# A change to a kernel

A Trainium2 kernel in raw Bass. Each change is traced through the code before it is run; then its result is given, and at the end why.

## The inputs

From the reference program:

~~~python
kernel_name = 'mk_early_fusion_d1_tok_img768_r4_c4f79b'
~~~

The reference program's inputs, by name, type and shape:

~~~text
x: float32 [4, 3, 96, 96]
txt: float32 [4, 512, 192]
L0_tok_curve: int32 [256, 2]
L0_tok_proj_w: float32 [192, 3]
L0_tok_proj_b: float32 [192]
L0_attn_Wq: float32 [192, 768]
L0_attn_Wk: float32 [192, 768]
L0_attn_Wv: float32 [192, 384]
L0_attn_Wg: float32 [192, 384]
L0_attn_Wo: float32 [384, 192]
L0_attn_gn_weight: float32 [384]
L0_attn_gn_bias: float32 [384]
L0_ffn_P: float32 [8, 192, 16]
L0_ffn_C: float32 [8, 64, 16]
L0_ffn_W1: float32 [8, 64, 16, 32]
L0_ffn_b1: float32 [8, 64, 32]
L0_ffn_W2: float32 [8, 64, 32, 16]
L0_ffn_b2: float32 [8, 64, 16]
L0_ffn_G1: float32 [128, 64]
L0_ffn_g1b: float32 [64]
L0_ffn_G2: float32 [64, 192]
L0_ffn_g2b: float32 [192]
~~~

## The kernel

This version passes the check below. Parts that the changes do not touch are left out, as marked.

~~~python
from contextlib import ExitStack
import concourse.bass as bass
from concourse import mybir
F32 = mybir.dt.float32
BF16 = mybir.dt.bfloat16
I32 = mybir.dt.int32
ALU = mybir.AluOpType
ACT = mybir.ActivationFunctionType
AXX = mybir.AxisListType.X
P = 128
B, CIN, IMG = 4, 3, 96
NPATCH, TXT, D = 256, 512, 192
# ... lines 13 to 15 left out
TILES = B * CH
PAIRS = TILES // 2
# ... lines 18 to 21 left out
S, R, M, TOPK, HID, GH = 8, 16, 64, 4, 32, 64
BLK = 512
NBLK = B * T // BLK
NIT = NBLK * 4
# ... lines 26 to 28 left out
GROUPS = NIT * 8
JBANK, PBANK, TBANK, WBANK, YBANK = 2, 3, 4, 5, 7
# ... lines 31 to 35 left out
def fused_layer(nc, t):
# ... lines 37 to 42 left out
    with ExitStack() as ctx:
# ... lines 44 to 50 left out
        ident = sb("ident", [P, P])
# ... lines 52 to 60 left out
        cblk = sb("cblk", [P, S * M])
# ... lines 62 to 77 left out
        with ExitStack() as region:
# ... lines 79 to 87 left out
            zp2 = alloc(region, "zp2", [P, 3, BLK], BF16)
# ... lines 89 to 140 left out
            xim = t1q[0:IMG, :, :, :].rearrange("p h a n -> p (h a n)")[:, 0:B * CIN * IMG]
            picked = pT[:, :, :, :].rearrange("p a h d -> p (a h d)")[:, 0:B * CIN * IMG]
        with ExitStack() as region:
            w1st = alloc(region, "w1st", [P, S, M * HID], BF16)
            ring = alloc(region, "ring", [P, RING, BLK])
            wbc = alloc(region, "wbc", [P, 4, 2, BLK])
            wT_odd = alloc(region, "wT_odd", [P, 4, BLK])
            w2cur = alloc(region, "w2cur", [P, 8, 4, 32])
            b2w = alloc(region, "b2w", [P, S, 32])
            sel = alloc(region, "sel", [P, 2, P], BF16)
            zq = (ring[:, 8:13, :].rearrange("p a n -> p (a n)").bitcast(BF16)[:, 0:9 * BLK]
                  .rearrange("p (b k n) -> p b k n", b=3, k=3))
        gap_x = ctx.enter_context(nc.sbuf_tensor("region_x", [P, 24352], F32))
        del gap_a, gap_b, gap_x
        ps = ctx.enter_context(nc.psum_tensor("ps", [P, 8 * 512], F32))
        def bank(n, a=0, b=512, p0=0, p1=P):
            return ps[p0:p1, n * 512 + a:n * 512 + b]
        block = ctx.enter_context(nc.Block())
        names = ("zeroed ld_img ld_text ld_row ld_col ld_wblk ld_q ld_k ld_vg ld_rope0 ld_rope1 ld_small ld_osc fill_set ld_mid ld_late ld_final ld_bias ld_sel ld_w1 ld_scr0 ld_scr1 st_w1 st_z hot seen picked_s pix_t pixt_s img image "
                 "st1 st2 ln_var ln_std ln_done xn_d xn_t xn_e "
                 "q_full k_full v_full g_full rq rk sq mq aq ak v_out g_out turned kept sc m st_full st_out flipped flip_s at_full o_out dchain "
                 "gn_in gn_m gn_dev gn_v gn_var gn_std gn_done yn yn_dve h_b yg_e yg_o yg_t wo_s res "
                 "x2_d x2_t x2_e z_s z_e z_hi z_r z_mid z_lo b_hi b_r b_mid "
                 "w_stored r_stored zst_ld wst_ld spread0 spread1 spread2 spread3 w2_lo w2_hi s_full s_copied t_full wT_done "
                 "t_top t_mr p_dist e_done n_done p_em p_w hi_done r_done mid_done lo_done "
                 "duo_full duo_gelu duo_w duo_done two_full two_gelu two_done tri_full tri_gelu tri_done "
                 "second_done y_kept u_full u_done o_full "
                 "ready w1_lo fin_h stored").split()
        s = {n: sem(n) for n in names}
        lent = "t_mr p_dist p_w lo_done p_em n_done".split()
        def sums_before(k):
            return 2 * (k - k // CH)
        def flips(k):
            return k < CH - 1
        def attention_over(eng):
            eng.wait_ge(s["o_out"], TILES)
            eng.wait_ge(s["g_out"], TILES)
            eng.wait_ge(s["st_out"], sums_before(PAIRS))
        def gates_of(tile):
            blk, col = divmod(tile, 4)
            return (wT_odd if blk % 2 else wT_even)[:, :, col * P:col * P + P]
        def z_parts_of(blk):
            return zp2[:, :, :] if blk == 2 else zp[:, :, :]
        def dist_of(tile):
            return dist2[:, tile % 2, :] if tile >= LEAD else dist[:, :]
# ... lines 186 to 191 stand in the diff
        def outs(a, b, step=1):
            half = a // HALF
            return (oT_a, oT_b)[half][:, a - half * HALF:b - half * HALF:step, :, :]
        def gated(a, b):
            half = a // HALF
            return (gate_a, gate_b)[half][:, a - half * HALF:b - half * HALF, :, :]
        def place(g):
            i, n = divmod(g, 8)
            return i, n, i // 4, (i // 2) % 2, i % 2
        def load_w1(eng, a):
            lo = 4 * a
            what = "ld_scr1" if a else "ld_scr0"
            for n, k in enumerate((0, 1, 0, 2, 0, 1)):
                eng.dma_start(w1st[R * n:R * n + R, lo:lo + 4, :],
                              w1_parts[k, 4 * a * R:4 * a * R + 4 * R, :]
                              .rearrange("(s r) n -> r s n", r=R)).then_inc(s[what], 16)
            for k in range(3):
                eng.dma_start(w1st[96 + k:97 + k, lo:lo + 4, :],
                              b1_parts[k, 64 * a:64 * a + 64, :]
                              .rearrange("(o s a) n -> o s (a n)", o=1, s=4)).then_inc(s[what], 16)
        @block.sync
        def _(sp):
            sp.dma_start(xim.rearrange("p (n x) -> p n x", x=IMG),
                         t["x"].rearrange("b c y x -> y (b c) x")).then_inc(s["ld_img"], 16)
            sp.dma_start(curve_bc[:, :, :], _bcast(t["curve"], IMG)).then_inc(s["ld_row"], 16)
            sp.dma_start(iota_p[:, :], t["iota_p"]).then_inc(s["ld_row"], 16)
            sp.dma_start(curve_n[:, :, :], t["curve"].rearrange("(n p) c -> p n c", p=P)).then_inc(s["ld_col"], 16)
            sp.dma_start(iota_x[:, :], t["iota_x"]).then_inc(s["ld_col"], 16)
            sp.dma_start(ident[:, :], t["ident"]).then_inc(s["ld_wblk"], 16)
            sp.dma_start(wblk[:, :], t["wblk"]).then_inc(s["ld_wblk"], 16)
# ... lines 222 to 225 left out
            for b in range(B):
                first = 12 * (b // 2) + 4 + b % 2
                sp.dma_start(h[:, first:first + 7:2, :],
                             t["txt"][b].rearrange("(c p) e -> p c e", p=P)).then_inc(s["ld_text"], 16)
            load_wcat("ld_q", 0, QK)
            sp.dma_start(rope[:, 0:2, :, :], t["rope"][:, 0:2, :, :]).then_inc(s["ld_rope0"], 16)
            load_wcat("ld_k", QK, 2 * QK)
            sp.dma_start(vscale[:, :, :], t["vscale"]).then_inc(s["ld_small"], 16)
            sp.dma_start(causal[:, :], t["causal"]).then_inc(s["ld_small"], 16)
            sp.dma_start(halves[:, :], t["halves"]).then_inc(s["ld_small"], 16)
            load_wcat("ld_vg", 2 * QK, 2 * QK + 2 * HV)
            sp.dma_start(oscale[:, :, :, :], t["oscale"]).then_inc(s["ld_osc"], 16)
            sp.dma_start(rope[:, 2:CH, :, :], t["rope"][:, 2:CH, :, :]).then_inc(s["ld_rope1"], 16)
            for dst, src in ((gnw[:, :], t["gnw"]), (gnb[:, :], t["gnb"]),
                             (wo[:, :, :], t["wo"].rearrange("(c p) e -> p c e", p=P)),
                             (pw[:, 0, :], t["pw"][0:P, :]), (pw[0:D2, 1, :], t["pw"][P:D, :]),
                             (cblk[:, :], t["cblk"])):
                sp.dma_start(dst, src).then_inc(s["ld_mid"], 16)
            sp.dma_start(w1f[:, :], t["w1"]).then_inc(s["ld_w1"], 16)
            sp.dma_start(b1f[:, :], t["b1"]).then_inc(s["ld_w1"], 16)
            sp.dma_start(w_parts[:, :, :, :, :, 3, :].rearrange("a j t r m n -> (a j t r m) n").bitcast(F32),
                         t["zeros"].to_broadcast([S * M // 2, B * T // 2])).then_inc(s["zeroed"], 16)
            sp.wait_ge(s["w1_lo"], 1)
            for k in range(3):
                sp.dma_start(w1_parts[k], w1p[:, k, :]).then_inc(s["st_w1"], 16)
                sp.dma_start(b1_parts[k], b1p[:, k, :]).then_inc(s["st_w1"], 16)
            def store_z(blk):
                sp.wait_ge(s["z_lo"], blk + 1)
                sp.dma_start(z_parts[:, :, blk * BLK:blk * BLK + BLK].rearrange("k p n -> p k n"),
                             z_parts_of(blk)).then_inc(s["st_z"], 16)
            def store_rows(tile):
                sp.wait_ge(s["wT_done"], tile + 1)
                blk, col = divmod(tile, 4)
                for jj in range(2):
                    sp.dma_start(w_rows[:, :, blk, jj, col * P:col * P + P].rearrange("a m n -> m a n"),
                                 gates_of(tile)[M * jj:M * jj + M, 1:4:2, :]).then_inc(s["r_stored"], 16)
            def store_gates(tile):
                sp.wait_ge(s["lo_done"], LENT + tile + 1)
                for k in range(3):
                    sp.dma_start(w_parts[:, :, :, :, :, k, tile * P:tile * P + P].rearrange("g j t r m n -> (j t r m) g n"),
                                 wp_of(tile)[:, k, :, :]).then_inc(s["w_stored"], 16)
            def load_z(m):
# ... lines 268 to 270 left out
                if a == 0:
                    sp.wait_ge(s["st_z"], 16 * blk + 16)
# ... lines 273 to 276 left out
            def load_gates(i):
                _, _, blk, a, kt = place(8 * i)
                sp.wait_ge(s["w_stored"], 48 * min(TILES, 4 * blk + 4))
# ... lines 280 to 295 left out
                    sp.wait_ge(s["tri_done"], g - 3)
                m = 32 * kt + 4 * n
                sp.dma_start(wbc[:, g % 4, :, :].rearrange("p j n -> p (j n)"),
                             w_rows[a, m:m + 4, blk, :, :].rearrange("m j n -> m (j n)")
                             .rearrange("(o m) n -> o m n", o=1).to_broadcast([HID, 4, 2 * BLK])).then_inc(s[f"spread{g % 4}"], 16)
            def store_out(blk):
                sp.wait_ge(s["fin_h"], 2 * blk + 2)
                for x in range(2):
                    sp.dma_start(out[2 * (blk // 3) + x, (blk % 3) * 2 * P:(blk % 3) * 2 * P + 2 * P, :]
                                 .rearrange("(k p) e -> p k e", p=P),
                                 h[:, blk * 4 + x:blk * 4 + 4:2, :]).then_inc(s["stored"], 16)
            store_rows(0)
            store_gates(0)
            store_rows(1)
            store_gates(1)
            def load_ones(m):
                sp.dma_start(zst[96:99, m, :, :].rearrange("p b n -> p (b n)").bitcast(F32),
                             t["ones"][:, 1024 * m:1024 * m + 1024]).then_inc(s["ld_late"], 16)
            store_z(0)
            sp.wait_ge(s["st_w1"], 96)
# ... lines 316 to 333 stand in the diff
            sp.wait_ge(s["st_z"], 16)
            load_z(0)
# ... lines 336 to 349 stand in the diff
                if n == 2 and i + 1 < NIT and (i + 1) % 4 != 0:
                    load_gates(i + 1)
                if n == 4 and i + 1 < NIT and (i + 1) % 4 == 0:
                    load_gates(i + 1)
                if n == 3 and i % 2 == 0 and i + 2 < NIT:
                    load_z(i // 2 + 1)
                if n == 5 and i % 4 == 1 and i > 1:
                    store_out(i // 4 - 1)
                if n in (1, 2) and i == 0:
                    store_z(n)
                if n >= 3 and i == 1:
                    dst, src = finals[n - 3]
                    sp.dma_start(dst, src).then_inc(s["ld_final"], 16)
                if n == 0 and i == 2:
                    sp.dma_start(g2b[:, :], t["g2"][GH:GH + 1, :].to_broadcast([P, D])).then_inc(s["ld_bias"], 16)
# ... lines 365 to 368 left out
                if i % 2 == 0 and n == 7 and tile < TILES:
                    store_rows(tile - 1)
                if i % 2 == 1 and tile <= TILES:
                    if n == 0:
                        store_gates(tile - 2)
                    if n == 1:
                        store_rows(tile - 1)
                    if n == 2:
                        store_gates(tile - 1)
# ... lines 378 to 380 left out
        def _(pe):
            def keep_warm(n, to):
                for _ in range(n):
                    pe.matmul(bank(to), vn[:, 0, 0:2, :].rearrange("p e v -> p (e v)"),
                              vn[:, :, :, :].rearrange("p a e v -> p (a e v)")[:, 0:512], start=True, stop=True)
            pe.wait_ge(s["fill_set"], 1)
            keep_warm(3, 7)
            pe.wait_ge(s["ld_img"], 16)
            pe.wait_ge(s["hot"], 1)
            for n in range(2):
# ... lines 391 to 393 left out
                mm.then_inc(s["seen"], 1)
            def turn_pix(n):
                pe.wait_ge(s["picked_s"], n + 1)
                pe.transpose(bank(6 + n, 0, P, 0, B * CIN + 1), pix[:, n, :], ident[:, :]).then_inc(s["pix_t"], 1)
            def image(n, k):
                pe.wait_ge(s["pixt_s"], n + 1)
                pe.matmul(bank(2 * n + k, 0, 384), pixT[:, n, :], wblk[:, 384 * k:384 * k + 384],
                          start=True, stop=True).then_inc(s["img"], 1)
            keep_warm(2, 7)
            pe.wait_ge(s["ld_wblk"], 16 * 2)
            turn_pix(0)
            image(0, 0)
            turn_pix(1)
            image(1, 0)
            image(0, 1)
            image(1, 1)
            keep_warm(2, 4)
            def xn_turn(k):
                pe.wait_ge(s["xn_d"], k + 1)
                for n in range(4):
                    mm = pe.transpose(bank(7, n * P, n * P + P), xn[:, n, :], ident[:, :])
                mm.then_inc(s["xn_t"], 1)
            def whole(to, k, x, col, n):
                for a in range(0, n, 512):
                    w = min(512, n - a)
                    pe.matmul(bank(to + a // 512, 0, w), xnT[:, k % 2, x, :], wcat[:, 0, col + a:col + a + w],
                              start=True, stop=False)
            def rest(to, step, k, col, n):
                for a in range(0, n, 512):
                    w = min(512, n - a)
                    for x in range(2):
                        mm = pe.matmul(bank(to + step * x + a // 512, 0, w), xnT[D2 * x:D2 * x + D2, k % 2, 2 + x, :],
# ... lines 426 to 447 left out
            def keys(k):
                if k == 0:
                    pe.wait_ge(s["ld_k"], 16 * 3)
# ... lines 451 to 457 left out
            def values(k):
                if k == 0:
                    pe.wait_ge(s["ld_vg"], 16 * 3)
# ... lines 461 to 478 left out
            def turn(k, x):
# ... lines 480 to 487 left out
                for e in range(H):
                    col = 4 * 512 + (x * H + e) * P
                    mm = pe.transpose(ps[:, col:col + P], t1k[:, x, e, :], ident[:, :])
# ... lines 491 to 507 left out
            def turn_state(k):
                pe.wait_ge(s["st_out"], 2 * k + 2)
                pe.wait_ge(s["xn_e"], k + 3)
                for x in range(2):
                    v = state[:, 0, x, :, :].rearrange("p h v -> p (h v)")
                    for g in range(VP):
                        mm = pe.transpose(bank(7 - x, g * P, g * P + P), v[:, g * P:g * P + P], ident[:, :])
# ... lines 515 to 525 left out
            def outputs(k, x):
                pe.wait_ge(s["m"], 2 * k + x + 1)
                if k % CH:
                    pe.wait_ge(s["st_out"], sums_before(k))
                if 0 < k < CH:
                    pe.wait_ge(s["flip_s"], 2 * k)
                for g in range(VP):
                    for part in range(2 if k % CH else 1):
                        for e in range(2):
                            o = bank(4 + x, g * P, g * P + P, e * DV, e * DV + DV)
                            if part == 0:
                                mm = pe.matmul(o, vn[:, x, 2 * g + e, :], pT[:, x, 2 * g + e, :], start=True,
                                               stop=(k % CH == 0))
                            else:
                                mm = pe.matmul(o, state[:, 1 if k < CH else k % 2, x, 2 * g + e, :], qT[:, (2 * g + e) // 3, (2 * g + e) % 3 * 2 + x, :],
                                               start=False, stop=True)
                mm.then_inc(s["at_full"], 1)
            def gn_mean(bb, to):
                pe.wait_ge(s["ld_small"], 16 * 3)
                pe.wait_ge(s["gn_in"], bb + 1)
                pe.matmul(bank(to, 0, 12), halves[:, :], gmv[:, 2 * bb:2 * bb + 2, :, :].rearrange("p b g k -> p (b g k)"),
                          start=True, stop=True).then_inc(s["gn_m"], 1)
            def gn_spread(bb, to):
                pe.wait_ge(s["gn_dev"], bb + 1)
                pe.matmul(bank(to, 0, 6), halves[:, :], gtmp[:, 1, :, :].rearrange("p b g -> p (b g)"),
                          start=True, stop=True).then_inc(s["gn_v"], 1)
            def wo_pair(k, to):
                if k >= PAIRS // 2:
                    pe.wait_ge(s["yg_t"], k - PAIRS // 2 + 1)
                elif k % 2:
                    pe.wait_ge(s["yg_o"], k // 2 + 1)
                else:
                    pe.wait_ge(s["yg_e"], k // 2 + 1)
                v = outs(2 * k, 2 * k + 2)
                for x in range(2):
                    for g in range(VP):
                        mm = pe.matmul(bank(to, x * D, x * D + D), v[:, x, g, :], wo[:, g, :], start=(g == 0),
                                       stop=(g == VP - 1))
                mm.then_inc(s["wo_s"], 1)
            def turn_x2(k, to):
                pe.wait_ge(s["x2_d"], k + 1)
                for x in range(2):
                    n = 2 * (k % 2) + x
                    pe.transpose(bank(to, x * P, x * P + P), x2[:, n, 0:P], ident[:, :])
                    mm = pe.transpose(bank(to, 256 + x * P, 256 + x * P + P, 0, D2), x2[:, n, P:D], ident[:, :])
                mm.then_inc(s["x2_t"], 1)
            def project_z(blk, to):
                pe.wait_ge(s["x2_e"], 2 * blk + 2)
                pe.matmul(bank(to), pw[:, 0, :], x2T[:, 0, :], start=True, stop=False)
                pe.matmul(bank(to), pw[0:D2, 1, :], x2T[0:D2, 1, :], start=False, stop=True).then_inc(s["z_s"], 1)
            def scores(tile, to):
                mm = pe.matmul(bank(to), zT[:, tile * P:tile * P + P], cblk[:, :], start=True, stop=True)
                mm.then_inc(s["s_full"], 1)
            def turn_gates(tile, to):
                pe.wait_ge(s["p_w"], LENT + tile + 1)
                for g in range(4):
                    mm = pe.transpose(bank(to, g * P, g * P + P),
                                      wn[:, 2 * g:2 * g + 2, :].rearrange("p s m -> p (s m)"), ident[:, :])
                mm.then_inc(s["t_full"], 1)
            xn_turn(0)
            pe.wait_ge(s["image"], 4)
            pe.wait_ge(s["ld_q"], 16 * 3)
            for k in range(PAIRS):
# ... lines 589 to 594 left out
                if k == 11:
                    pe.wait_ge(s["res"], 5)
                    turn_gates(1, 7)
# ... lines 598 to 609 left out
                if k == 11:
                    pe.wait_ge(s["wT_done"], 2)
# ... lines 612 to 619 left out
                if k == 7:
                    gn_spread(0, 7)
                if k == 8:
                    pe.wait_ge(s["ld_mid"], 16 * 6)
                    wo_pair(0, 7)
                if k == 9:
                    project_z(0, 7)
                if k == 10:
                    pe.wait_ge(s["s_copied"], 2)
                    wo_pair(3, 7)
                if k == 11:
                    pe.wait_ge(s["s_copied"], 3)
                    wo_pair(5, 7)
                if last:
# ... lines 634 to 636 left out
                    outputs(p, 0)
                    outputs(p, 1)
                if k == 8:
                    pe.wait_ge(s["res"], 1)
                    wo_pair(1, 7)
# ... lines 642 to 644 left out
                if k == 10:
                    pe.wait_ge(s["res"], 4)
                    turn_gates(0, 7)
                values(k)
                if k + 1 < PAIRS:
                    if k == 7:
                        pe.wait_ge(s["gn_var"], 1)
                    if k == 8:
                        pe.wait_ge(s["res"], 2)
                    if k == 9:
                        pe.wait_ge(s["s_copied"], 1)
                    if k == 10:
                        pe.wait_ge(s["wT_done"], 1)
                    xn_turn(k + 1)
                gates(k)
                if k == 9:
                    pe.wait_ge(s["xn_e"], 11)
                    wo_pair(2, 7)
                if k == 10:
                    pe.wait_ge(s["xn_e"], 12)
                    wo_pair(4, 7)
# ... lines 666 to 674 stand in the diff
            turn_gates(2, 1)
            pe.wait_ge(s["res"], 6)
# ... lines 677 to 698 stand in the diff
            scores(LEAD, PBANK)
            pe.wait_ge(s["wT_done"], 4)
            wo_pair(9, 1)
            pe.wait_ge(s["res"], 7)
            wo_pair(10, 4)
            pe.wait_ge(s["res"], 8)
            wo_pair(11, 5)
# ... lines 706 to 712 stand in the diff
                to = (0, 1, JBANK, TBANK)[j]
                col = kt * (32 * HID) + n * P
                return pe.matmul(bank(to), w1st[0:99, 4 * a + j, col:col + P], zst[0:99, (i // 2) % 2, j, :],
                                 start=True, stop=True)
            def duo_firsts(g):
                if g % 16 == 0:
# ... lines 719 to 724 stand in the diff
                first(g, 1).then_inc(s["duo_full"], 1)
            def tri_first(g):
                if g > 0:
                    pe.wait_ge(s["tri_gelu"], g)
                else:
                    pe.wait_ge(s["res"], PAIRS - 1)
                first(g, 3).then_inc(s["tri_full"], 1)
            def two_first(g):
                if g > 0:
                    pe.wait_ge(s["two_done"], g)
                first(g, 2).then_inc(s["two_full"], 1)
            def duo_gates(g):
                i, n, blk, a, kt = place(g)
                if n == 0:
                    pe.wait_ge(s["wst_ld"], 48 * (i + 1))
                if g > 0:
                    pe.wait_ge(s["duo_done"], g)
                else:
                    pe.wait_ge(s["res"], PAIRS)
# ... lines 744 to 748 left out
            def second(g):
# ... lines 750 to 754 left out
                if n == 0 and kt == 0:
                    pe.wait_ge(s["wT_done"], 4 * blk + 4)
# ... lines 757 to 770 left out
            def first_final(blk, to):
                if blk == 0:
                    pe.wait_ge(s["ld_final"], 16 * 5)
                pe.wait_ge(s["y_kept"], 2 * blk + 2)
                for a in range(2):
                    for half in range(2):
                        mm = pe.matmul(bank(to, 0, 2 * P, GH * half, GH * half + GH), g1[:, a, :],
# ... lines 778 to 780 left out
            def second_final(blk, half, to):
# ... lines 782 to 784 left out
                for n in range(2):
                    mm = pe.matmul(bank(to, n * D, n * D + D), uT[GH * half:GH * half + GH, n * P:n * P + P],
# ... lines 787 to 792 left out
            for g in range(GROUPS):
                i, n = divmod(g, 8)
                tile = i + LEAD
                if i in (4, 8, 12):
                    later = i // 4 + 2
                    if n == 0:
                        pe.wait_ge(s["wT_done"], tile - 1)
                        pe.wait_ge(s["s_copied"], tile + 1)
                        turn_x2(2 * later, PBANK)
                    if n == 1:
                        pe.wait_ge(s["x2_e"], 2 * later + 1)
                        turn_x2(2 * later + 1, PBANK)
                    if n == 2:
                        project_z(later, PBANK)
                    if n == 4:
                        pe.wait_ge(s["z_e"], later + 1)
                if n == 4 and tile + 1 < TILES:
# ... lines 810 to 815 stand in the diff
                    tri_first(g + 1)
                if i % 2 == 0 and tile < TILES:
                    if n == 5:
                        pe.wait_ge(s["s_copied"], min(TILES, tile + 2))
                        turn_gates(tile - 1, PBANK)
                    if n == 7:
                        pe.wait_ge(s["wT_done"], tile)
                        turn_gates(tile, PBANK)
                if g >= 2 and g % 16 != 2:
                    second(g - 2)
                if i % 4 == 1 and i > 1:
                    if n == 0:
                        pe.wait_ge(s["wT_done"], min(TILES, tile))
                        first_final(i // 4 - 1, PBANK)
                    if n == 2:
                        second_final(i // 4 - 1, 0, PBANK)
                    if n == 3:
                        second_final(i // 4 - 1, 1, PBANK)
                if g + 1 < GROUPS:
# ... lines 835 to 838 left out
            second(GROUPS - 2)
            second(GROUPS - 1)
            first_final(NBLK - 1, PBANK)
            pe.wait_ge(s["duo_done"], GROUPS)
# ... lines 843 to 845 left out
        def _(act):
            act.wait_ge(s["fill_set"], 1)
            act.activation(act_carrier[:, :], act_carrier[:, :], ACT.Sqrt)
            def pix_out(n):
                act.wait_ge(s["pix_t"], n + 1)
                act.copy(pixT[:, n, :], bank(6 + n, 0, P, 0, B * CIN + 1)).then_inc(s["pixt_s"], 1)
            def image_out(m, n, k):
                act.wait_ge(s["img"], m)
                act.copy(h[:, 12 * k + 2 * n:12 * k + 2 * n + 2, :],
                         bank(2 * n + k, 0, 384).rearrange("p (b e) -> p b e", b=2)).then_inc(s["image"], 1)
# ... lines 856 to 905 left out
                for x in range(2):
                    tile = 2 * k + x
                    mm = act.activation(x2[:, 2 * (k % 2) + x, :], h[:, tile, :], ACT.Identity,
                                        bias=shift[:, tile:tile + 1], scale=rstd[:, tile:tile + 1])
                mm.then_inc(s["x2_d"], 1)
            def x2_out(k, at):
                act.wait_ge(s["x2_t"], k + 1)
                if k > 1:
                    act.wait_ge(s["z_s"], k // 2)
                col = (k % 2) * 2 * P
                act.copy(x2T[:, 0, col:col + 2 * P], bank(at, 0, 2 * P))
                act.copy(x2T[0:D2, 1, col:col + 2 * P], bank(at, 2 * P, 4 * P, 0, D2)).then_inc(s["x2_e"], 1)
            def z_out(blk, at):
                act.wait_ge(s["z_s"], blk + 1)
# ... lines 920 to 925 stand in the diff
            def z_mid(blk):
                act.wait_ge(s["z_r"], blk + 1)
                act.copy(z_parts_of(blk)[:, 1, :], zr[:, :]).then_inc(s["z_mid"], 1)
            def copy_scores(tile, at):
                act.wait_ge(s["s_full"], tile + 1)
                act.wait_ge(s["t_mr"], LENT + tile)
                act.wait_ge(s["p_dist"], LENT + tile)
                act.copy(sc[:, :, 0:M], bank(at).rearrange("p (s m) -> p s m", m=M)).then_inc(s["s_copied"], 1)
            def exps(tile):
                act.wait_ge(s["p_dist"], LENT + tile + 1)
                act.activation(dist[:, :], dist[:, :], ACT.Exp).then_inc(s["e_done"], 1)
            def pair_exps(tile):
                act.wait_ge(s["p_dist"], LENT + tile + 1)
                if tile == LEAD:
# ... lines 940 to 943 left out
            def keep_gates(tile, at):
                act.wait_ge(s["t_full"], tile + 1)
                if tile >= 8:
                    act.wait_ge(s["r_stored"], 32 * (tile - 7))
                    act.wait_ge(s["lo_done"], LENT + tile - 7)
                act.copy(gates_of(tile), bank(at).rearrange("p (g n) -> p g n", g=4)).then_inc(s["wT_done"], 1)
# ... lines 950 to 952 left out
            act.activation(act_carrier[:, :], ident[:, 0:1], ACT.Silu)
            for k in range(PAIRS):
# ... lines 955 to 963 left out
                if k == 11:
                    keep_gates(1, 7)
# ... lines 966 to 969 left out
                if k == 1:
                    act.wait_ge(s["ld_w1"], 32)
# ... lines 972 to 987 left out
                if k == 10:
# ... lines 989 to 991 left out
                    keep_gates(0, 7)
# ... lines 993 to 997 left out
                if k + 1 < PAIRS:
                    xn_out(k + 1)
                if k == 6:
                    act.wait_ge(s["st_w1"], 96)
                for x in range(2):
                    act.wait_ge(s["g_full"], k + 1)
                    act.activation(gated(2 * k + x, 2 * k + x + 1).rearrange("p o g n -> p (o g n)"), bank(2 + x, 0, 384),
                                   ACT.Silu).then_inc(s["g_out"], 1)
                if k == 8:
                    ln_root(3, 0, 4)
            keep(PAIRS - 1, 0)
            copy_scores(3, 0)
            keep(PAIRS - 1, 1)
            exps(3)
            ln_root(4, 4, 12)
# ... lines 1013 to 1021 stand in the diff
            z_out(1, 7)
            x2_out(4, 2)
            x2_out(5, 3)
            normed(1, 1)
            copy_scores(4, 0)
            z_out(2, 7)
            z_high(1)
            z_high(2)
            act.activation(act_carrier[:, :], ident[:, 0:1], ACT.Gelu_apprx_tanh)
            z_mid(1)
            copy_scores(LEAD, PBANK)
            z_mid(2)
            def keep_y(m):
                act.wait_ge(s["second_done"], 16 * m + 16)
# ... lines 1036 to 1038 left out
            def final_gelu(blk, at):
                act.wait_ge(s["u_full"], blk + 1)
                if blk == 0:
                    act.wait_ge(s["ld_final"], 16 * 5)
# ... lines 1043 to 1046 left out
            for g in range(GROUPS):
# ... lines 1048 to 1053 left out
                if i % 2 == 0 and n == 6 and tile < TILES:
                    keep_gates(tile - 1, PBANK)
                if i % 2 == 1 and n == 0 and tile <= TILES:
                    keep_gates(tile - 1, PBANK)
# ... lines 1058 to 1063 left out
                if i in (4, 8, 12):
                    later = i // 4 + 2
                    if n == 0:
                        x2_out(2 * later, PBANK)
                    if n == 1:
                        x2_out(2 * later + 1, PBANK)
                    if n == 2:
                        z_out(later, PBANK)
# ... lines 1072 to 1074 left out
                if n == 1 and i % 4 == 1 and i > 1:
                    final_gelu(i // 4 - 1, PBANK)
# ... lines 1077 to 1080 left out
                if n == 4 and tile + 1 < TILES:
                    copy_scores(tile + 1, PBANK)
            keep_y(2 * NBLK - 1)
            final_gelu(NBLK - 1, PBANK)
        @block.vector
        def _(dve):
# ... lines 1087 to 1092 left out
            dve.wait_ge(s["ld_row"], 16 * 2)
            dve.tensor_scalar(row_hot[:, :], curve_bc[:, :, 1], iota_p[0:IMG, 0:1], None, ALU.is_equal).then_inc(s["hot"], 1)
            dve.wait_ge(s["ld_col"], 16 * 2)
# ... lines 1096 to 1099 left out
            for n in range(2):
                dve.wait_ge(s["seen"], n + 1)
# ... lines 1102 to 1105 left out
                dve.tensor_reduce(pix[:, n, 0:B * CIN], picked.rearrange("p (n x) -> p n x", x=IMG), AXX,
                                  ALU.add).then_inc(s["picked_s"], 1)
                dve.wait_ge(s["picked_s"], n + 1)
# ... lines 1109 to 1112 left out
            dve.wait_ge(s["ld_text"], 64)
            tile_stats(texts[0:6])
            dve.wait_ge(s["image"], 2)
            tile_stats(range(4))
            def variances(a, b):
                st = stats[:, a:b, :]
                l0, l1, l2 = lns[:, 0, a:b], lns[:, 1, a:b], lns[:, 2, a:b]
                link(dve.tensor_tensor(l0, st[:, :, 1], st[:, :, 4], ALU.add))
                link(dve.tensor_scalar(mean[:, a:b], l0, 0.5, None, ALU.mult))
                link(dve.tensor_tensor(l1, st[:, :, 1], st[:, :, 4], ALU.subtract))
                link(dve.tensor_tensor(l0, l1, l1, ALU.mult))
                link(dve.tensor_tensor(l1, st[:, :, 2], st[:, :, 5], ALU.add))
                link(dve.tensor_scalar(l1, l1, 1.0 / D, EPS, ALU.mult, ALU.add))
                dve.scalar_tensor_tensor(l2, l0, 0.25, l1, ALU.mult, ALU.add).then_inc(s["ln_var"], 1)
# ... lines 1127 to 1129 left out
            def shifts(n, a, b):
                inverses(n, a, b)
                dve.scalar_tensor_tensor(shift[:, a:b], mean[:, a:b], -1.0, rstd[:, a:b], ALU.mult,
                                         ALU.mult).then_inc(s["ln_done"], 1)
            dve.wait_ge(s["st1"], 10)
            variances(0, 4)
# ... lines 1136 to 1147 left out
            dve.wait_ge(s["image"], 4)
# ... lines 1149 to 1151 left out
            variances(4, TILES)
            inverses(2, 4, TILES)
            dve.wait_ge(s["ld_rope0"], 16)
            def rotate_queries(k, x):
# ... lines 1156 to 1160 left out
                if k == 2 and x == 1:
                    dve.wait_ge(s["ld_rope1"], 16)
# ... lines 1163 to 1178 left out
            def values(k, x):
                dve.wait_ge(s["v_full"], k + 1)
                if k == 0:
                    dve.wait_ge(s["ld_small"], 16 * 3)
# ... lines 1183 to 1219 left out
            def mask(k, x):
                dve.wait_ge(s["sc"], 2 * k + 2)
                if k > 0:
                    dve.wait_ge(s["at_full"], 2 * (k - 1) + x + 1)
                col = 4 * 512 + x * QK
                dve.tensor_tensor(pT[:, x, :, :], ps[:, col:col + QK].rearrange("p (h n) -> p h n", n=P),
                                  _mid(causal[:, :], H), ALU.mult).then_inc(s["m"], 1)
            def outputs(k, x):
                dve.wait_ge(s["at_full"], 2 * k + x + 1)
                if k == 0:
                    dve.wait_ge(s["ld_osc"], 16)
                dve.tensor_tensor(outs(2 * k + x, 2 * k + x + 1).rearrange("p o g n -> p (o g n)"), bank(4 + x, 0, HV),
                                  oscale[:, k % CH, :, :].rearrange("p g n -> p (g n)"), ALU.mult).then_inc(s["o_out"], 1)
# ... lines 1233 to 1256 left out
            def gn_scale(bb):
                dve.wait_ge(s["gn_std"], bb + 1)
                dve.wait_ge(s["ld_mid"], 16 * 6)
# ... lines 1260 to 1264 left out
            def gate_mul(k):
# ... lines 1266 to 1271 left out
                if k < PAIRS // 2:
# ... lines 1273 to 1288 left out
            def row_stats(k):
                dve.wait_ge(s["res"], k + 1)
                dve.bn_stats(stats[:, 2 * k, :], h[:, 2 * k, :])
                dve.bn_stats(stats[:, 2 * k + 1, :], h[:, 2 * k + 1, :]).then_inc(s["st2"], 1)
# ... lines 1293 to 1338 left out
            for k in range(PAIRS):
                p = k - 1
                last = p >= 0
                if k + 1 < PAIRS:
                    xn_make(k + 1)
                if k == 9:
                    shifts(3, 0, 4)
# ... lines 1346 to 1352 left out
                if last:
                    mask(p, 0)
                    mask(p, 1)
# ... lines 1356 to 1386 left out
                if last:
                    outputs(p, 0)
                    if p % CH < CH - 1:
                        add_sums(p, 0)
                    outputs(p, 1)
# ... lines 1392 to 1397 left out
                if k == 6:
                    dve.wait_ge(s["st_w1"], 96)
# ... lines 1400 to 1402 left out
                if k == 6:
                    gn_aggr(0)
                if k == 7:
                    gn_scale(0)
                if k == 8:
                    row_stats(0)
                    row_stats(1)
                    dve.wait_ge(s["st2"], 2)
                    variances(0, 4)
                if k == 9:
                    dve.wait_ge(s["wo_s"], 2)
                    dve.memset(sc[:, :, M:M + 4], FILLER)
                    largest(0, 0, S)
                if k == 11:
# ... lines 1417 to 1432 stand in the diff
            gn_aggr(1)
            gn_dev(1, 6)
            gn_var(1, 6)
            gn_scale(1)
            normed(6, 6)
            gate_mul(6)
            normed(7, 8)
            gate_mul(7)
            gate_mul(8)
            largest(4, 0, S)
            gate_mul(9)
            mark(4, 0, S)
            residual(6, 4)
            gate_mul(10)
# ... lines 1447 to 1459 left out
            for g in range(GROUPS):
# ... lines 1461 to 1475 left out
                if i % 4 == 1 and i > 1 and n in (2, 3):
                    finish(i // 4 - 1, n - 2, PBANK)
# ... lines 1478 to 1480 left out
                if i == 2 and n == 3:
                    row_stats(10)
                    row_stats(11)
                    dve.wait_ge(s["st2"], PAIRS)
                    variances(12, 24)
                if i == 2 and n == 4:
                    shifts(5, 12, 24)
# ... lines 1488 to 1501 left out
        def _(pool):
            pool.memset(act_carrier[:, :], 1.0)
            pool.memset(vn[:, :, :, :], 0.0).then_inc(s["fill_set"], 1)
# ... lines 1505 to 1516 left out
            def swapped_queries(k, x):
                pool.wait_ge(s["sq"], 2 * k + x + 1)
                if k == 0 and x == 0:
                    pool.wait_ge(s["ld_rope0"], 16)
                if k == 2 and x == 0:
                    pool.wait_ge(s["ld_rope1"], 16)
# ... lines 1523 to 1545 left out
                pool.tensor_tensor(z_parts_of(blk)[:, 2, :], zr[:, :], z_parts_of(blk)[:, 1, :], ALU.subtract).then_inc(s["z_lo"], 1)
            def distances(tile):
                pool.wait_ge(s["p_em"], LENT + before(tile))
                pool.wait_ge(s["n_done"], LENT + before(tile) * 2)
                pool.wait_ge(s["t_top"], tile * 2 + 2)
                pool.wait_ge(s["s_copied"], tile + 1)
                pool.tensor_tensor(dist_of(tile)[:, 0:S * M].rearrange("p (s m) -> p s m", m=M), sc[:, :, 0:M],
                                   _last(top8[:, :, 0], M), ALU.subtract)
                pool.tensor_tensor(dist_of(tile)[:, S * M:].rearrange("p (s k) -> p s k", k=TOPK), top8[:, :, 0:TOPK],
                                   _last(top8[:, :, 0], TOPK), ALU.subtract).then_inc(s["p_dist"], 1)
            def weights(tile):
                pool.wait_ge(s["p_em"], LENT + tile + 1)
                pool.wait_ge(s["n_done"], LENT + tile * 2 + 2)
                if tile > 0:
                    pool.wait_ge(s["t_full"], tile)
# ... lines 1561 to 1567 stand in the diff
                pool.tensor_tensor(wr[:, :, :], gates_of(tile)[:, 0:4:2, :], wp_of(tile)[:, 0, :, :], ALU.subtract).then_inc(s["r_done"], 1)
            def low_parts(tile):
                pool.wait_ge(s["r_done"], tile + 1)
                pool.tensor_copy(wp_of(tile)[:, 1, :, :], wr[:, :, :]).then_inc(s["mid_done"], 1)
                pool.wait_ge(s["mid_done"], tile + 1)
                pool.tensor_tensor(wp_of(tile)[:, 2, :, :], wr[:, :, :], wp_of(tile)[:, 1, :, :], ALU.subtract).then_inc(s["lo_done"], 1)
            def x2_make(k, x):
                pool.wait_ge(s["ln_done"], 3)
                pool.wait_ge(s["x2_t"], k - 1)
                tile = 2 * k + x
                ins = pool.tensor_scalar(x2[:, 2 * (k % 2) + x, :], h[:, tile, :], mean[:, tile:tile + 1],
                                         rstd[:, tile:tile + 1], ALU.subtract, ALU.mult)
                if x == 1:
                    ins.then_inc(s["x2_d"], 1)
            def add_bias(blk, half):
# ... lines 1583 to 1585 left out
            for k in range(PAIRS):
# ... lines 1587 to 1646 left out
            for g in range(GROUPS):
# ... lines 1648 to 1655 left out
                if i == 4 and n == 0:
                    pool.wait_ge(s["ld_bias"], 16)
# ... lines 1658 to 1686 left out
def constants():
# ... lines 1688 to 1708 left out
    halves = np.kron(np.eye(2), np.ones((DV, DV))) / DV
    f = np.float32
    return {"rope": rope.astype(f), "oscale": osc.astype(f), "vscale": vsc.astype(f),
            "causal": np.triu(np.ones((P, P))).astype(f), "ident": np.eye(P, dtype=f),
            "sel": sel.reshape(P, 2 * P).view(f), "halves": halves.astype(f),
            "zeros": np.zeros((1, B * T // 2), f), "iota_p": np.arange(P, dtype=f)[:, None], "iota_x": np.tile(np.arange(IMG, dtype=f), (P, 1)),
            "ones": np.full((3, 2048), 0x3F803F80, dtype=np.uint32).view(f)}
def layouts(i):
# ... lines 1717 to 1723 left out
    cblk = np.zeros((S, R, S, M), f)
    for k in range(S):
        cblk[k, :, k, :] = g["L0_ffn_C"][k].T
# ... lines 1727 to 1743 left out
    return {
# ... lines 1745 to 1748 left out
        "pw": g["L0_ffn_P"].transpose(1, 0, 2).reshape(D, S * R), "cblk": cblk.reshape(P, S * M),
# ... lines 1750 to 1767 left out
~~~

## The check

Each version is built for the chip and then run in the instruction-level simulator with its race detector on. The run must end, and the outputs must be finite and agree with the reference within bounds. A version can fail by a data race, a semaphore race, a deadlock, NaN or inf, wrong values, a read of memory that it has not written, or a refusal by the build. The simulator fills memory that was never written with NaN and refuses most reads of bytes that still belong to an earlier tile. The race detector takes semaphore waits and drains, with what follows from them, as order. Queue order serves between TensorE's matmuls and transposes, except in the row-tile case below; on another engine it does not order a compute instruction's write after an earlier compute instruction's read, whatever the distance. It also counts as data races, when nothing orders them, two engines on one PSUM bank and 32-partition quadrant, reads included; two matmuls from different row tiles of one tiling mode into one bank and quadrant; and two Pool instructions in which different Q7 cores both read or both write the same 16 partitions, the cores being counted from each operand's start partition. A wait on an engine's compute instruction covers its earlier compute instructions. Most reads of SBUF or PSUM bytes last written under another tensor's name are refused, padding included.

## Change 1, to the kernel above

~~~diff
--- before.py
+++ after.py
@@ -186,6 +186,8 @@
         def mr_of(tile):
             return mr2[:, tile % 2, :, :] if tile >= LEAD else mr[:, :, :]
         def wp_of(tile):
+            if tile == 3:
+                return zp2[:, :, 0:2 * P].rearrange("p k (a n) -> p k a n", a=2)
             return wp2[:, tile % 2, :, :, :] if tile >= LEAD else wp[:, :, :, :]
         def before(tile):
             return tile - 1 if tile >= LEAD else tile
@@ -316,18 +318,18 @@
             sp.wait_ge(s["g_full"], PAIRS)
             load_w1(sp, 0)
             store_rows(2)
-            store_rows(3)
-            store_gates(2)
-            store_gates(3)
             sp.wait_ge(s["aq"], TILES)
             sp.wait_ge(s["ak"], TILES)
             attention_over(sp)
             sp.wait_ge(s["wo_s"], PAIRS // 2)
             sp.dma_start(sel[:, :, :].rearrange("p q n -> p (q n)").bitcast(F32), t["sel"]).then_inc(s["ld_sel"], 16)
+            store_rows(3)
+            store_gates(2)
+            store_gates(3)
             sp.dma_start(b2w[:, :, :], t["b2"]).then_inc(s["ld_late"], 16)
             load_w2(0, 0)
             load_w2(0, 1)
-            for g in range(3):
+            for g in range(4):
                 spread(g)
             sp.wait_ge(s["yg_t"], 2)
             load_ones(0)
@@ -336,14 +338,14 @@
             sp.wait_ge(s["yg_t"], 4)
             sp.wait_ge(s["zeroed"], 16)
             load_gates(0)
+            load_w1(sp, 1)
             load_ones(1)
-            load_w1(sp, 1)
             finals = ((g1[:, :, :], t["g1"]), (g1b[0:GH, 0:1], t["g1b"]), (g1b[GH:P, 0:1], t["g1b"]),
                       (g2[0:GH, :], t["g2"][0:GH, :]), (g2[GH:P, :], t["g2"][0:GH, :]))
             for g in range(GROUPS):
                 i, n = divmod(g, 8)
                 tile = i + LEAD
-                if g + 3 < GROUPS:
+                if 0 < g < GROUPS - 3:
                     spread(g + 3)
                 if n == 1 and i > 0:
                     load_w2(i, 1)
@@ -666,9 +668,9 @@
             turn(PAIRS - 1, 0)
             pe.wait_ge(s["v_out"], TILES)
             scores(3, 0)
-            def keep_clock(n):
+            def keep_clock(n, to=7):
                 for _ in range(n):
-                    pe.matmul(bank(7), ident[:, :], cblk[:, :], start=True, stop=True)
+                    pe.matmul(bank(to), ident[:, :], cblk[:, :], start=True, stop=True)
             turn(PAIRS - 1, 1)
             heads(PAIRS - 1, 0)
             heads(PAIRS - 1, 1)
@@ -677,22 +679,22 @@
             keep_clock(1)
             outputs(PAIRS - 1, 0)
             outputs(PAIRS - 1, 1)
-            pe.wait_ge(s["wT_done"], 3)
-            turn_gates(3, 1)
             pe.wait_ge(s["g_out"], TILES)
             turn_x2(2, 2)
             turn_x2(3, 3)
+            pe.wait_ge(s["wT_done"], 3)
+            turn_gates(3, 1)
             keep_clock(1)
             gn_mean(1, 6)
+            gn_spread(1, 6)
             project_z(1, 7)
             turn_x2(4, 2)
-            gn_spread(1, 6)
             turn_x2(5, 3)
             pe.wait_ge(s["z_e"], 2)
             pe.wait_ge(s["s_copied"], 4)
             scores(4, 0)
+            wo_pair(6, 4)
             project_z(2, 7)
-            wo_pair(6, 4)
             wo_pair(7, 5)
             wo_pair(8, 2)
             pe.wait_ge(s["z_e"], 3)
@@ -706,7 +708,7 @@
             pe.wait_ge(s["s_copied"], 5)
             pe.wait_ge(s["res"], 10)
             pe.wait_ge(s["ld_sel"], 16)
-            pe.wait_ge(s["ld_late"], 16 * 3)
+            pe.wait_ge(s["ld_late"], 16 * 2)
             pe.wait_ge(s["ld_scr0"], 16 * 9)
             def first(g, j):
                 i, n, blk, a, kt = place(g)
@@ -719,6 +721,7 @@
                     pe.wait_ge(s["zst_ld"], 96 * (g // 16 + 1))
                 if g == 16:
                     pe.wait_ge(s["ld_scr1"], 16 * 9)
+                    pe.wait_ge(s["ld_late"], 16 * 3)
                 if g > 0:
                     pe.wait_ge(s["duo_gelu"], g)
                 first(g, 0)
@@ -810,6 +813,8 @@
                     pe.wait_ge(s["wT_done"], tile if i % 2 else tile - 1)
                     if i > 4:
                         pe.wait_ge(s["fin_h"], 2 * ((i - 1) // 4))
+                    if i == 2:
+                        keep_clock(1, PBANK)
                     scores(tile + 1, PBANK)
                 if g + 1 < GROUPS:
                     duo_firsts(g + 1)
@@ -920,6 +925,8 @@
                 act.copy(zT[:, blk * BLK:blk * BLK + BLK], bank(at)).then_inc(s["z_e"], 1)
             def z_high(blk):
                 act.wait_ge(s["z_e"], blk + 1)
+                if blk == 2:
+                    act.wait_ge(s["w_stored"], 48 * 4)
                 if blk > 0:
                     act.wait_ge(s["st_z"], 16 * (blk - 1 if blk in (2, 3) else blk))
                 act.copy(z_parts_of(blk)[:, 0, :], zT[:, blk * BLK:blk * BLK + BLK]).then_inc(s["z_hi"], 1)
@@ -1013,9 +1020,9 @@
             keep_gates(2, 1)
             x2_make(2, 2)
             x2_make(3, 2)
-            keep_gates(3, 1)
             x2_out(2, 2)
             x2_out(3, 3)
+            keep_gates(3, 1)
             x2_make(4, 2)
             x2_make(5, 2)
             gn_root(1)
@@ -1417,16 +1424,16 @@
                     chosen_exps(2)
                     normaliser(2)
                     row_stats(5)
-                    dve.wait_ge(s["st2"], 6)
-                    variances(4, 12)
             largest(3, 0, S)
             mark(3, 0, S)
+            dve.wait_ge(s["st2"], 6)
+            variances(4, 12)
+            mask(PAIRS - 1, 0)
+            mask(PAIRS - 1, 1)
+            shifts(4, 4, 12)
             chosen_exps(3)
-            mask(PAIRS - 1, 0)
-            shifts(4, 4, 12)
-            mask(PAIRS - 1, 1)
+            outputs(PAIRS - 1, 0)
             normaliser(3)
-            outputs(PAIRS - 1, 0)
             group_stats(PAIRS - 1, 0)
             outputs(PAIRS - 1, 1)
             group_stats(PAIRS - 1, 1)
@@ -1561,7 +1568,7 @@
                 pool.tensor_tensor(wn[:, :, :], mr_of(tile)[:, :, 0:M], _last(norm[:, tile % 2, 1, :], M), ALU.mult).then_inc(s["p_w"], 1)
             def high_part(tile):
                 pool.wait_ge(s["wT_done"], tile + 1)
-                if tile > 0:
+                if tile > 0 and tile != 3:
                     pool.wait_ge(s["w_stored"], 48 * before(tile))
                 pool.tensor_copy(wp_of(tile)[:, 0, :, :], gates_of(tile)[:, 0:4:2, :]).then_inc(s["hi_done"], 1)
                 pool.wait_ge(s["hi_done"], tile + 1)
~~~

### Trace

1. Hunks in order.
 - `wp_of(3)` becomes a view of `zp2`.
 - SP: `store_rows(3)`, `store_gates(2)` and `store_gates(3)` move behind the attention and `wo_s` waits; `spread(3)` moves before the loop; `load_w1(sp, 1)` precedes `load_ones(1)`.
 - The loop's spread guard is `0 < g < GROUPS - 3`.
 - PE: `keep_clock` gets a bank argument; `turn_gates(3, 1)` follows `turn_x2(2/3)`; `gn_spread(1, 6)` precedes `project_z(1, 7)`; `wo_pair(6, 4)` precedes `project_z(2, 7)`.
 - PE: the `ld_late` wait is split into 32 and, at g=16, 48; there is an extra matmul into PBANK at i=2.
 - ACT: `z_high(2)` waits for `w_stored` 192; `keep_gates(3, 1)` follows `x2_out(2/3)`.
 - DVE: variances, masks, shifts, `chosen_exps(3)`, outputs and `normaliser(3)` are reordered.
 - Pool: tile 3 drops its `w_stored` wait.

2. Shape of the new view. `zp2` is [P,3,512] BF16. The slice 0:256 with a=2 gives [P,3,2,128]. `gates_of(3)[:, 0:4:2, :]` is [P,2,128], and `wp_of(tile)[:, k, :, :]` is the same. The DMA destination `(j t r m) g n` is 128 by 2 by 128. The operands fit, and Pool touches only SBUF.

3. Who else owns `zp2`? Only block 2, through `z_parts_of`. Its first writer is `z_high(2)`, which now waits for `w_stored >= 48 * 4`. Stores run 0, 1, 2, 3 at 48 each, so 192 is all four. `store_gates(3)` first waits for `lo_done` LENT+4, which covers Pool's reads of parts 0 and 1. Could tile 4's store supply part of the 192? Pool's `high_part(4)` waits for 48·before(4)=192 first, so it cannot. The block-2 mid and low writes follow `z_hi`. That closes the overwrite of tile 3.

4. Tile 3's first write: Pool waits for `wT_done` 4 only. `zp2` has no earlier reader in the printed lines. Placement: `zp2` is in the first region, and the second region may share its addresses. Block 2 is still stored from `zp2` at i=0, n=2, after `w1st`, `sel`, `b2w` and wbc slots 0 to 3 were loaded. Those loads therefore cannot lie on it.

5. `wr` is shared, and the removed 144 wait implied `lo_done` of tile 2. Does tile 3's subtract overwrite `wr` while tile 2's low part reads it? Pool queue order does not serve. Before the subtract, `pool.wait_ge(s["hi_done"], tile + 1)` waits on a Pool instruction issued after tile 2's low part, if the unseen order is 2 then 3. A wait covers the earlier ones, so `wr` is ordered. Tile 4 goes back to `wp` and waits for 192, so tile 2's store is done.

6. Deadlock through the new ACT wait. `z_high(2)` needs SP's `store_gates(3)`. SP needs `aq`, `ak`, `o_out`, `g_out`, `st_out` and `wo_s` 6. `wo_pair` 0, 1, 2, 3, 4, 5 are issued inside the k loop, and the last outputs follow it on PE before any z of block 2. Then `store_rows(3)` needs `wT_done` 4, which ACT raises before `z_out(1, 7)`. Pool's parts for 2 and 3 need `w_stored` 96 for tile 2, from stores placed before SP's attention waits. `z_high(1)` needs only `st_z` 16, from `store_z(0)`, earlier on SP. Pool's exact loop is left out, so its order cannot be confirmed.

7. PE and ACT after the loop. PE: `turn_gates(2,1)`, outputs, `turn_x2(2,2)`, `turn_x2(3,3)`, then `turn_gates(3,1)`. ACT: `keep_gates(2)`, makes 2 and 3, `x2_out` 2 and 3, `keep_gates(3)`. The orders match. Banks 2 and 3 are free after `g_out` TILES. `turn_x2(4, 2)` waits for `x2_d` 5, whose ACT instruction follows `x2_out(2)`. Bank 1 is reused by `wo_pair(9, 1)` after `wT_done` 4. `keep_clock` on bank 7 follows `res` 6.

8. `gn_spread(1, 6)` waits for `gn_dev` 2, which DVE gives after reading `gn_mean`'s bank 6. DVE's printed path there needs no `project_z(1)`. `wo_pair(6, 4)` waits for `yg_t` 1; `gate_mul(6)` precedes `largest(4)` on DVE, and `scores(4, 0)` is already issued. Bank 4's last reader, `outputs(PAIRS - 1, 0)`, comes earlier on DVE. No cycle appears.

9. DVE. ACT's `ln_root(4, 4, 12)` follows `copy_scores(3, 0)`, which `largest(3)` needs, so variances behind `largest(3)` are reachable. The masks need `sc`, and PE issues the heads without `shifts(4)`. `chosen_exps(3)` needs `exps(3)`, which ACT issues before `ln_root`. `outputs(...,0)` waits for `at_full`, which of the reordered DVE steps needs only the masks. `normaliser(3)` then feeds `p_w` for `turn_gates(3)`, now later on PE. For tile 2 `chosen_exps` and `normaliser` stand adjacent, so no order was borrowed from the instructions between. The numbering of `ln_var` and `ln_done` is unchanged.

10. The extra matmul at i=2, n=4 (g=20) writes bank 3. The last reader is ACT `copy_scores(7)` at its g=12. PE passed `duo_gelu >= 20` in `duo_firsts(20)`, and ACT issues those gelus after that copy. `keep_gates(5)` is covered by `wT_done` 6. TensorE writes before `scores(8)` are in queue order. `ident` and `cblk` are still whole.

11. Spreads. Before the loop come 0 to 3, then g=1 gives 4, and g=GROUPS−4 gives the last. For slot 3 a `tri_done` wait for g−3 = 0 would be trivially met. The rows of block 0 are all issued before `spread(0)`; its `r_stored` wait is left out. Slot 3 now loads before `yg_t` 2 and 4. The printed lines do not show what lies under it; slots 0 to 2 already load at this point.

12. `ld_late`: b2w 16, `load_ones(0)` 16, `load_ones(1)` 16. PE waits for 32. Could `load_ones(1)` fill in for an unfinished `load_ones(0)`? The Trainium skill's DMA page warns that two DMAs in flight on one semaphore can do that, and nothing printed awaits `load_ones(0)` first. This is the sharpest suspicion. The same shape stands unchanged in `load_z(2)`: `st_z` 32 is awaited with `store_z(1)` and `store_z(2)` both issued on SP, and `high_part(6)` awaits 240 with stores 4 and 5 issued. That suggests the detector accepts increments of one queue in order, without proving it. At g=16 the wait for 48 covers `zst` slot 1, whose first reader is i=2.

13. Weighing. No certain fault was found. The `ld_late` split is the one possible semaphore race; the early slot-3 spread comes next. The riskiest new access is tile 3's parts in `zp2`, closed by `act.wait_ge(s["w_stored"], 48 * 4)`. The forecast is a pass, with the semaphore race as the main alternative.

Verdict before the run: it passes the check (chance of passing: 66 in 100).

### Result

The version failed with a semaphore race.

~~~text
SemaphoreRace: PE (I-3123) waits for semaphore $115 ld_late >= 32, which can be met by SP (I-142) (incremented it to 16), SP (I-154) (incremented it to 32) and also by SP (I-154) (incremented it to 32), SP (I-178) (incremented it to 48): on hardware the wait may pass after either.
~~~

## Trying a fix

Step 12 found this: PE's wait for `ld_late` >= 32 counts I-142 (b2w, to 16) and I-154 (`load_ones(0)`, to 32); I-178 is `load_ones(1)`, to 48. An SP wait for 32 before that load orders its increment after both, keeping the split.

~~~diff
--- before.py
+++ after.py
@@ -340,4 +340,5 @@
             load_gates(0)
             load_w1(sp, 1)
+            sp.wait_ge(s["ld_late"], 16 * 2)
             load_ones(1)
             finals = ((g1[:, :, :], t["g1"]), (g1b[0:GH, 0:1], t["g1b"]), (g1b[GH:P, 0:1], t["g1b"]),
~~~

The third increment is issued only after SP has seen the first two, so PE's wait for 32 has one possible set of sources, and the wait for 48 counts all three. SP waits only on its own earlier loads, so no cycle arises. The remaining risk is a fault hidden behind this one, such as tile 3's parts in `zp2` or the early fourth spread; a pass is likelier. Chance of passing: 77 in 100.

The patched version passed the check.

The run confirms that SP's wait before `load_ones(1)` ends the race and that no other fault the check catches lay behind it; the patched version was not run on a chip. It cures the fault and keeps the split. `load_ones(1)` and SP's later work can no longer be issued while the first two loads are in flight. Counting that load on `ld_scr1`, whose wait at the same g=16 would then have to rise to `16 * 10`, is another place, untested.

## Why change 1 failed

The rule is on the Trainium skill's DMA page: DMAs in flight on one semaphore can fill each other's count, since the engines finish independently. An increment that a wait does not count is safe if ordered after the wait or after the counted increments. Before the change PE waited for the full sum, which no smaller subset meets. On a chip this wait may otherwise pass before the data of `zst[96:99, 0]` or of `b2w` has landed.

The trace in hindsight. Step 12 found the right semaphore and cited the right page, then set it aside: "That suggests the detector accepts increments of one queue in order". That was inferred from `st_z` and `w_stored` waits whose protection had not been traced. The flagged increments all come from SP, so the inference is false. Why those other waits pass is not settled here. Step 12 also asked only about an unfinished `load_ones(0)`; the message's second set leaves out the `b2w` load.

Step 13 then called the race merely possible, although it follows from the printed counts and the rule on the cited page. Its second-ranked doubt, the early `spread(3)`, remains in the patched version and did not fail there.

To carry over. Where a wait on a semaphore shared by several DMAs asks for less than their full sum, and the waiter's earlier waits do not already show it met, list every subset of increments that can reach its value, and order each increment that the wait does not count after the wait or after the increments that it counts, or count that DMA elsewhere. Order on one issuing queue does not supply that order.
